# A change to a kernel

A Trainium2 kernel in raw Bass. Each change is traced through the code before it is run; then its result is given, and at the end why.

## The inputs

From the reference program:

~~~python
kernel_name = 'mk_adj_resnorm_d4_adj_r2_b6daa0'
~~~

The reference program's inputs, by name, type and shape:

~~~text
x: float32 [32, 256, 384]
adj: bool [32, 256, 256]
L0_gnn_W: float32 [12, 384, 32]
L0_gnn_b: float32 [32]
L0_gnn_w_src: float32 [12, 32, 1]
L0_gnn_w_dst: float32 [12, 32, 1]
L0_gnn_H_w: float32 [384, 384]
L0_gnn_H_b: float32 [384]
L1_gnn_Wq: float32 [384, 384]
L1_gnn_bq: float32 [384]
L1_gnn_Wk: float32 [384, 384]
L1_gnn_bk: float32 [384]
L1_gnn_Wv: float32 [384, 384]
L1_gnn_bv: float32 [384]
L1_gnn_Wf: float32 [384, 384]
L1_gnn_bf: float32 [384]
L2_gnn_Wq: float32 [384, 384]
L2_gnn_bq: float32 [384]
L2_gnn_Wk: float32 [384, 384]
L2_gnn_bk: float32 [384]
L2_gnn_Wv: float32 [384, 384]
L2_gnn_bv: float32 [384]
L2_gnn_Wf: float32 [384, 384]
L2_gnn_bf: float32 [384]
L3_gnn_Wq: float32 [384, 384]
L3_gnn_bq: float32 [384]
L3_gnn_Wk: float32 [384, 384]
L3_gnn_bk: float32 [384]
L3_gnn_Wv: float32 [384, 384]
L3_gnn_bv: float32 [384]
L3_gnn_Wf: float32 [384, 384]
L3_gnn_bf: float32 [384]
~~~

## The kernel

This version passes the check below. Parts that the changes do not touch are left out, as marked.

~~~python
import concourse.bass as bass
from concourse import mybir
from contextlib import ExitStack
F32 = mybir.dt.float32
F32R = mybir.dt.float32r
BF16 = mybir.dt.bfloat16
U8 = mybir.dt.uint8
ALU = mybir.AluOpType
ACT = mybir.ActivationFunctionType
P = 128
B, N, D = 32, 256, 384
NT = N // P
DC = D // P
# ... lines 14 to 16 left out
GAT_HEADS, GAT_DIM = 12, 32
HEADS, HEAD_DIM = 6, 64
# ... lines 19 to 23 left out
def at(per_unit, half, u, n):
    return half * (2 * per_unit) + (u * per_unit + n + START)
def start(eng, *sems):
    for s in sems:
        eng.sem_inc(s, START)
def f32(ap):
    return ap.bitcast(F32)
def every_slot(eng, first, slot):
    last = first + (HALVES - 1)
# ... lines 33 to 41 left out
def behind(cur, prev, heads, j, lag):
    unit, h = (cur, j - lag) if j >= lag else (prev, j - lag + heads)
    return (*unit, h) if unit else None
def held(eng, sem, value, passed):
    eng.wait_ge(sem, value)
    eng.sem_inc(passed, 1)
def product(pe, out, a, b, first=True, last=True):
# ... lines 49 to 57 stand in the diff
        def sem(name):
            return ctx.enter_context(nc.semaphore("g_" + name))
        x_sb = [sb(f"x{p}", [P, NT, D]) for p in range(2)]
        adj_sb = [sb(f"adj{p}", [P, NT, N], U8) for p in range(2)]
        mask = [sb(f"mask{p}", [P, NT, N], BF16) for p in range(2)]
        w_stage = sb("w_stage", [P, 2, DC, D])
        w_hi, w_lo = sb("w_hi", [P, 2, DC, D], F32R), sb("w_lo", [P, 2, DC, D], F32R)
        sd_stage = sb("sd_stage", [P, DC, P])
        sd_hi, sd_lo = sb("sd_hi", [P, DC, P], F32R), sb("sd_lo", [P, DC, P], F32R)
        b_sb = sb("b", [P, D])
        hb_stage, hb_hi, hb = sb("hb_stage", [2 * 32, D]), sb("hb_hi", [2 * 32, D], F32R), sb("hb", [2 * 32, D], F32R)
        ones = sb("ones", [2 * 32, P], F32R)
# ... lines 70 to 76 stand in the diff
        xt_hi, xt_lo = sb("xt_hi", [P, DC, N], F32R), sb("xt_lo", [P, DC, N], F32R)
# ... lines 78 to 91 stand in the diff
        residual = [sb(f"residual{p}", [P, NT, D]) for p in range(2)]
        mix = sb("mix", [P, NT, D])
        stats = sb("stats", [P, NT, 6])
        mv = sb("mv", [P, NT, 2])
# ... lines 96 to 98 left out
        z_ps = [ctx.enter_context(nc.psum_tensor(f"g_z{i}", [P, NT, N], F32)) for i in range(2)]
        pt_ps = [ctx.enter_context(nc.psum_tensor(f"g_pt{i}", [P, NT, N], F32)) for i in range(2)]
        cx_ps = [ctx.enter_context(nc.psum_tensor(f"g_cx{i}", [P, 512], F32)) for i in range(2)]
        pj_ps = [ctx.enter_context(nc.psum_tensor(f"g_pj{i}", [P, 512], F32)) for i in range(2)]
        passed = sem("passed")
# ... lines 104 to 110 stand in the diff
        pj_hi = sem("pj_hi")
        hi_copied = sem("hi_copied")
        pj_read = sem("pj_read")
# ... lines 114 to 120 stand in the diff
        gated, summed, bn, aggr = sem("gated"), sem("summed"), sem("bn"), sem("aggr")
        var_eps, rstd_done, ln_done = sem("var_eps"), sem("rstd_done"), sem("ln_done")
        X, H, TT, G, SD, LAST = 0, 2, 4, 6, 7, 8
        ALL = tuple(range(DC))
        PE_PLAN = {0: [(X, ALL)], 1: [], 2: [(X + 1, ALL)], 3: [(H, (0, 1))], 4: [(H, (2,))], 5: [(H + 1, (0, 1))], 6: [(H + 1, (2,))],
                   7: [(TT, ALL)], 8: [(TT + 1, ALL)], 9: [(G, ALL)], 10: [(SD, ALL)], 11: [(LAST, ALL)]}
        PLAN = {j: k for j, made in PE_PLAN.items() for k, chunks in made if DC - 1 in chunks}
# ... lines 128 to 140 stand in the diff
        block = ctx.enter_context(nc.Block())
        @block.sync
        def _(sp):
            def load(half, u):
                s = half * 2 + u
                sp.dma_start(x_sb[u][:, :, :], x[bass.ds(s, 1), :, :].rearrange("o (t p) d -> p (o t) d", p=P)).then_inc(x_loaded[u], 16)
                sp.dma_start(adj_sb[u][:, :, :], adj[bass.ds(s, 1), :, :].rearrange("o (t p) d -> p (o t) d", p=P)).then_inc(x_loaded[u], 16)
            def store(half, u):
                held(sp, ln_done, at(NT, half, u, NT), passed)
# ... lines 150 to 156 stand in the diff
            load_att_weights(sp, att_w, 0, att_w_stage, att_w_loaded)
            def load_again(half, u):
                held(sp, x_used, at(1, half, u, 1), passed)
# ... lines 160 to 171 left out
            for u in range(2):
                sp.wait_ge(stored[u], 16 * HALVES + START)
        @block.gpsimd
# ... lines 175 to 182 stand in the diff
                held(pool, x_loaded[u], half * 32 + 32, passed)
                pool.tensor_scalar(mask[u][:, :, :], adj_sb[u][:, :, :], -1.0, -MASKED_GAT, ALU.add, ALU.mult).then_inc(mask_ready, 1)
            def inverse_std(half, u, eps):
                held(pool, aggr, at(NT, half, u, NT), passed)
# ... lines 187 to 189 left out
            def add_bias(half, u):
                for t in range(NT):
                    pool.wait_ge(back_read, at(NT, half, u, t + 1))
                    last = pool.tensor_tensor(cx[:, t, :], cx[:, t, :], b_sb[:, :], ALU.add)
                last.then_inc(ctx_bias, 1)
            def total(half, u):
                held(pool, gated, at(1, half, u, 1), passed)
                pool.tensor_tensor(mix[:, :, :], mix[:, :, :], residual[u][:, :, :], ALU.add).then_inc(summed, 1)
            def share_of_x(half, u):
                pool.wait_ge(summed, at(1, half, u, -1))
                held(pool, gate_done, at(NT, half, u, NT), passed)
# ... lines 201 to 203 left out
            def layer_norm(half, u):
                pool.wait_ge(stored[u], half * 16 + START)
                held(pool, rstd_done, at(1, half, u, 1), passed)
                for t in range(NT):
                    pool.tensor_scalar(out_sb[u][:, t, :], mix[:, t, :], mv[:, t, 0:1], rstd[:, t:t + 1], ALU.subtract, ALU.mult).then_inc(ln_done, 1)
            def slot(cur, nxt, prev):
                for j in range(GAT_HEADS):
# ... lines 211 to 217 left out
                        total(*prev)
                    if prev and j == 11:
                        inverse_std(*prev, 4 * EPS)
# ... lines 221 to 234 stand in the diff
            act.activation(hb_hi[:, :], hb_stage[:, :], ACT.Identity).then_inc(w_hi_done, 1)
# ... lines 236 to 242 stand in the diff
                if k == SD:
                    act.activation(sd[u][:, :], ps[:, 0:N], ACT.Identity).then_inc(pj_hi, 1)
# ... lines 245 to 256 stand in the diff
                act.wait_ge(gated, at(1, half, u, -1))
                act.wait_ge(pj_made, step(half, u, k) + 1)
                act.activation(gate[u][:, t, :], pj_bank(k)[:, 0:D], ACT.Tanh, scale=0.5).then_inc(gate_done, 1)
            def slot(cur, nxt, prev):
                for j in range(GAT_HEADS):
                    if cur:
                        act.wait_ge(scores, at(GAT_HEADS, *cur, j + 1))
                        act.wait_ge(exped, at(GAT_HEADS, *cur, j - 2))
                        act.activation(v_sb[:, j % 3], z_ps[j % 2][:, :, :], ACT.Relu, scale=-0.8).then_inc(lrelu, 1)
                    if head := behind(cur, prev, GAT_HEADS, j, 1):
                        half, u, h = head
                        act.wait_ge(maxed, at(GAT_HEADS, half, u, h + 1))
                        act.wait_ge(transposed, at(GAT_HEADS, half, u, h - 3))
                        for t in range(NT):
                            last = act.activation(exps[:, h % 4, t, :], v_sb[:, h % 3, t, :], ACT.Exp, scale=-1.0,
                                                  bias=nmax[:, u, h, t:t + 1], accum_out=sums[:, u, h, t:t + 1])
# ... lines 273 to 289 stand in the diff
                    if nxt and PLAN.get(j) in (G, LAST):
                        gate_tanh(*nxt, PLAN[j])
# ... lines 292 to 299 stand in the diff
            for m in range(2):
                dve.wait_ge(w_hi_done, m + 1)
                dve.tensor_tensor(w_lo[:, m], w_stage[:, m], f32(w_hi[:, m]), ALU.subtract).then_inc(w_split, 1)
            dve.wait_ge(w_hi_done, 3)
            dve.tensor_tensor(sd_lo[:, :, :], sd_stage[:, :, :], f32(sd_hi[:, :, :]), ALU.subtract).then_inc(w_split, 1)
            dve.wait_ge(w_hi_done, 4)
            dve.tensor_tensor(hb[32:64, :], hb_stage[32:64, :], f32(hb_hi[32:64, :]), ALU.subtract).then_inc(w_split, 1)
            def lo_of_step(half, u, k):
                ps = pj_bank(k)
                if k in COPY_STEPS:
                    hi, lo, first = (xt_hi, xt_lo, X) if k < H else (tt_hi, tt_lo, TT)
                    cols = slice((k - first) * P, (k - first + 1) * P)
                    src = ps[:, 0:D].rearrange("p (c n) -> p c n", c=DC)
                    dve.wait_ge(pj_made, step(half, u, k) + 1)
                    dve.tensor_copy(hi[:, :, cols], src).then_inc(hi_copied, 1)
# ... lines 315 to 331 stand in the diff
            def divide(half, u, t):
                dve.wait_ge(inverted, at(1, half, u, 1))
                dve.wait_ge(back_made, at(NT, half, u, t + 1))
                dve.tensor_tensor(cx[:, t, :].rearrange("p (h e) -> p h e", e=GAT_DIM),
                                  back_bank[:, 0:D].rearrange("p (h e) -> p h e", e=GAT_DIM),
                                  recs[:, u, :, t].unsqueeze(2).to_broadcast([P, GAT_HEADS, GAT_DIM]), ALU.mult).then_inc(back_read, 1)
            def elu_argument(half, u):
                dve.wait_ge(ctx_bias, at(1, half, u, 1))
                dve.tensor_scalar(ce[:, :, :], cx[:, :, :], 0.0, None, ALU.min).then_inc(ctx_min, 1)
            def elu_and_gate(half, u):
                dve.wait_ge(ctx_exp, at(1, half, u, 1))
                dve.scalar_tensor_tensor(cx[:, :, :], ce[:, :, :], -1.0, cx[:, :, :], ALU.add, ALU.max).then_inc(elu_done, 1)
                dve.wait_ge(elu_done, at(1, half, u, 1))
                dve.wait_ge(ln_done, at(NT, half, u, 0))
                dve.scalar_tensor_tensor(mix[:, :, :], gate[u][:, :, :], 1.0, cx[:, :, :], ALU.add, ALU.mult).then_inc(gated, 1)
            def statistics(half, u):
                dve.wait_ge(summed, at(1, half, u, 1))
                for t in range(NT):
                    dve.bn_stats(stats[:, t, :], mix[:, t, :]).then_inc(bn, 1)
                for t in range(NT):
                    held(dve, bn, at(NT, half, u, t + 1), passed)
                    dve.bn_aggr(mv[:, t, :], stats[:, t, :]).then_inc(aggr, 1)
            def slot(cur, nxt, prev):
                for j in range(GAT_HEADS):
                    if cur:
                        held(dve, lrelu, at(GAT_HEADS, *cur, j + 1), passed)
# ... lines 358 to 361 left out
                        last.then_inc(maxed, 1)
                    if prev and j - 1 in BACK_PLAN:
                        divide(*prev, BACK_PLAN[j - 1])
                    if prev and j == 9:
# ... lines 366 to 375 stand in the diff
                        elu_argument(*prev)
                    if prev and j == 11:
                        statistics(*prev)
            every_slot(dve, 0, slot)
        @block.tensor
        def _(pe):
            start(pe, pj_made, back_made, scores, transposed, contexts)
            def make_step(half, u, k, chunks):
                ps = pj_bank(k)
                if chunks[0] == 0:
                    if k == X:
                        pe.wait_ge(pj_read, reads(half, u, SD) - len(READ_STEPS))
                    elif k == TT:
                        pe.wait_ge(back_read, at(NT, half, u, -NT))
# ... lines 390 to 397 stand in the diff
                    for c in chunks:
                        last = pe.transpose(ps[:, c * P:(c + 1) * P], x_sb[u][:, t, c * P:(c + 1) * P], ident[:, :])
                elif k in (H, H + 1, G, LAST):
                    m = 0 if k in (H, H + 1) else 1
                    t = 0 if k in (H, G) else 1
                    rows = slice(t * P, (t + 1) * P)
                    for c in chunks:
                        last = product(pe, ps[:, 0:D], (xt_hi[:, c, rows], xt_lo[:, c, rows]), (w_hi[:, m, c, :], w_lo[:, m, c, :]),
                                       first=c == 0, last=m == 0 and c == DC - 1)
                    if m == 1 and DC - 1 in chunks:
                        last = pe.matmul(ps[:, 0:D], ones[:, :], hb[:, :], start=False, stop=True)
                elif k in (TT, TT + 1):
                    t = k - TT
                    for c in chunks:
                        last = pe.transpose(ps[:, c * P:(c + 1) * P], th[:, t, c * P:(c + 1) * P], ident[:, :])
                else:
                    for c in chunks:
                        last = product(pe, ps[:, 0:N], (sd_hi[:, c, :], sd_lo[:, c, :]), (tt_hi[:, c, :], tt_lo[:, c, :]),
# ... lines 416 to 418 left out
            def make_back(half, u, t, cur, nxt):
                if t == 0:
                    pe.wait_ge(ctx_read, at(GROUPS, half, u, GROUPS))
                    if nxt:
                        pe.wait_ge(pj_read, reads(*nxt, X + 1))
                    else:
# ... lines 425 to 433 stand in the diff
                        half, u = cur
                        if j == 0:
                            pe.wait_ge(pj_read, reads(half, u, SD))
                            pe.wait_ge(mask_ready, at(1, half, u, 1))
                        pe.wait_ge(maxed, at(GAT_HEADS, half, u, j - 1))
                        for t in range(NT):
                            z = z_ps[j % 2][:, t, :]
                            pe.matmul(z, sel_dst[:, j, :], sd[u][:, :], start=True, stop=False)
                            pe.matmul(z, sd[u][:, t * P:(t + 1) * P], sel_src[:, j, :], start=False, stop=False)
                            last = pe.matmul(z, ident_bf[:, :], mask[u][:, t, :], start=False, stop=True)
                        last.then_inc(scores, 1)
                    for k, chunks in PE_PLAN[j] if nxt else ():
                        make_step(*nxt, k, chunks)
# ... lines 447 to 472 stand in the diff
            every_slot(pe, 0, slot)
def attention_phase(nc, y, adj, w, b_col, b_row, ident_dram, w_stage, w_loaded):
    STEPS = 7
    Q, K, V, O = range(4)
    with ExitStack() as ctx:
        def sb(name, shape, dt=F32):
            return ctx.enter_context(nc.sbuf_tensor("a_" + name, shape, dt))
        def sem(name):
            return ctx.enter_context(nc.semaphore("a_" + name))
        x_sb = [sb(f"x{p}", [P, NT, D]) for p in range(2)]
        adj_sb = [sb(f"adj{p}", [P, NT, N], U8) for p in range(2)]
        mask = [sb(f"mask{p}", [P, NT, N]) for p in range(2)]
# ... lines 485 to 487 left out
        ident = sb("ident", [P, P])
        half_neg = sb("half_neg", [P, NT])
        xt_hi, xt_lo = sb("xt_hi", [P, DC, N], F32R), sb("xt_lo", [P, DC, N], F32R)
        qk_hi = [sb(f"qk_hi{p}", [P, DC, 2, N], F32R) for p in range(2)]
        qk_lo = [sb(f"qk_lo{p}", [P, DC, 2, N], F32R) for p in range(2)]
        v = sb("v", [P, NT, D])
        v_split_sb = [sb(f"v_split{p}", [P, NT, HEADS, P], F32R) for p in range(2)]
        logits = sb("logits", [P, 2, NT, N])
        probs = sb("probs", [P, 4, NT, N])
# ... lines 497 to 499 left out
        pt_hi, pt_lo = sb("pt_hi", [P, 2, NT, N], F32R), sb("pt_lo", [P, 2, NT, N], F32R)
        moved = sb("moved", [P, N])
        ct = sb("ct", [P, N])
        ct_hi, ct_lo = sb("ct_hi", [P, DC, N], F32R), sb("ct_lo", [P, DC, N], F32R)
# ... lines 504 to 510 left out
        s_ps = [ctx.enter_context(nc.psum_tensor(f"a_s{i}", [P, NT, N], F32)) for i in range(2)]
        pt_ps = [ctx.enter_context(nc.psum_tensor(f"a_pt{i}", [P, NT, N], F32)) for i in range(2)]
        cx_ps = [ctx.enter_context(nc.psum_tensor(f"a_cx{i}", [P, 512], F32)) for i in range(2)]
# ... lines 514 to 518 left out
        half_ready = sem("half_ready")
# ... lines 520 to 522 left out
        pj_hi = sem("pj_hi")
        pj_read = sem("pj_read")
        v_read = sem("v_read")
        back_made, back_read = sem("back_made"), sem("back_read")
        v_hi_done, v_split = sem("v_hi_done"), sem("v_split")
        scores, maxed, exped = sem("scores"), sem("maxed"), sem("exped")
        inverted, normed = sem("inverted"), sem("normed")
        transposed, pt_hi_done, pt_split = sem("transposed"), sem("pt_hi_done"), sem("pt_split")
        contexts, ct_moved, ct_added = sem("contexts"), sem("ct_moved"), sem("ct_added")
        ct_hi_done, ct_split = sem("ct_hi_done"), sem("ct_split")
        bn, aggr, var_eps, rstd_done, ln_done = sem("bn"), sem("aggr"), sem("var_eps"), sem("rstd_done"), sem("ln_done")
        X, C, VS = 0, 2, 5
        HI_STEPS = VS
        BACK_AT = VS + 1
        PLAN = {0: X, 2: C + 1, 3: C + 2, 4: VS}
        LATE_PLAN = {0: X + 1, 1: C, 5: VS + 1}
        BACK_PLAN, LATE_BACK_PLAN = {5: 1}, {4: 0}
        T_LAG, C_LAG = 2, 3
# ... lines 541 to 544 left out
        def back_bank(u, t):
# ... lines 546 to 548 left out
        def rows_of(s):
            return slice(s * HEAD_DIM, (s + 1) * HEAD_DIM)
# ... lines 551 to 558 left out
        def _(sp):
            def load(pair, u):
                sp.dma_start(x_sb[u][:, :, :], samples(pair, u)).then_inc(x_loaded[u], 16)
                sp.dma_start(adj_sb[u][:, :, :], adj[bass.ds(pair * 2 + u, 1), :, :].rearrange("o (t p) d -> p (o t) d", p=P)).then_inc(x_loaded[u], 16)
            def load_biases(layer):
                sp.dma_start(bc_stage[:, :, :], b_col[bass.ds(layer, 1), :, :].rearrange("o p n -> p (o n)").rearrange("p (m c) -> p m c", m=3)).then_inc(bias_loaded, 16)
                sp.dma_start(br_stage[:, :], b_row[bass.ds(layer, 1), :].rearrange("o n -> (o n)").partition_broadcast(P)).then_inc(bias_loaded, 16)
# ... lines 566 to 586 left out
            sp.dma_start(ident[:, :], ident_dram).then_inc(ident_loaded, 16)
# ... lines 588 to 590 left out
            with sp.Fori(0, LAYERS - 1) as layer:
# ... lines 592 to 594 left out
                load_att_weights(sp, w, layer + 1, w_stage, w_loaded)
# ... lines 596 to 600 left out
        def _(pool):
            start(pool, mask_ready, x_biased, v_split, rstd_done, var_eps, ln_done)
            pool.memset(half_neg[:, :], -0.5).then_inc(half_ready, 1)
            pool.wait_ge(half_ready, 1)
            def make_mask(half, u, prev):
                if prev:
                    pool.wait_ge(maxed, at(HEADS, *prev, HEADS))
                held(pool, x_loaded[u], half * 32 + 32, passed)
                pool.tensor_scalar(mask[u][:, :, :], adj_sb[u][:, :, :], -1.0, -NEG * HEAD_DIM ** 0.5, ALU.add, ALU.mult).then_inc(mask_ready, 1)
            def add_output_bias(half, u):
                pool.wait_ge(pj_made, step(half, u, C))
                pool.wait_ge(back_read, at(NT, half, u, -NT))
# ... lines 613 to 615 left out
            def low_v(half, u, t):
                pool.wait_ge(v_hi_done, at(NT, half, u, t + 1))
                src = v[:, t, :].rearrange("p (h two d) -> p h two d", two=2, d=HEAD_DIM)
                for s in range(2):
                    hi, lo = v_parts(u, t, s)
# ... lines 621 to 627 left out
            def layer_norm(half, u):
                pool.wait_ge(stored[u], half * 16 + START)
                held(pool, rstd_done, at(1, half, u, 1), passed)
                for t in range(NT):
                    pool.tensor_scalar(out_sb[u][:, t, :], mix[:, t, :], mv[:, t, 0:1], rstd[:, t:t + 1], ALU.subtract, ALU.mult).then_inc(ln_done, 1)
# ... lines 633 to 648 left out
        def _(act):
            start(act, pj_hi, v_read, v_hi_done, exped, pt_hi_done, ct_moved, ct_hi_done)
            def copy_v(half, u, t):
                act.wait_ge(pj_made, step(half, u, VS + t) + 1)
                act.wait_ge(v_split, at(NT, half, u, 0))
                act.activation(v[:, t, :], pj_bank(u, VS + t)[:, 0:D], ACT.Identity).then_inc(v_read, 1)
            def hi_of_v(half, u, t):
                act.wait_ge(v_read, at(NT, half, u, t + 1))
                src = v[:, t, :].rearrange("p (h two d) -> p h two d", two=2, d=HEAD_DIM)
# ... lines 658 to 660 left out
            def hi_of_step(half, u, k):
                ps = pj_bank(u, k)
                act.wait_ge(pj_made, step(half, u, k) + 1)
                if k < C:
                    cols = slice((k - X) * P, (k - X + 1) * P)
                    act.activation(xt_hi[:, :, cols], ps[:, 0:D].rearrange("p (c n) -> p c n", c=DC), ACT.Identity).then_inc(pj_hi, 1)
                else:
# ... lines 668 to 670 left out
                    last.then_inc(pj_hi, 1)
            def begin(layer):
                act.wait_ge(w_loaded, layer * 16 + 16)
                act.wait_ge(back_made, layer * (NT * B) + START)
                for m in range(4):
                    act.activation(w_hi[:, m], w_stage[:, m], ACT.Identity).then_inc(w_hi_done, 1)
                act.wait_ge(b_ready, layer + 1)
            def slot(cur, nxt, prev):
                for j in range(HEADS):
                    if nxt and j - 1 in LATE_PLAN:
                        hi_of_step(*nxt, LATE_PLAN[j - 1])
                    if head := behind(cur, prev, HEADS, j, 1):
                        half, u, h = head
                        i = (HEADS * u + h) % 4
                        act.wait_ge(maxed, at(HEADS, half, u, h + 1))
# ... lines 686 to 689 left out
                        last.then_inc(exped, 1)
# ... lines 691 to 694 left out
                    if head := behind(cur, prev, HEADS, j, T_LAG):
                        half, u, h = head
                        act.wait_ge(transposed, at(HEADS, half, u, h + 1))
                        act.wait_ge(contexts, at(HEADS, half, u, h - 1))
                        act.activation(pt_hi[:, h % 2], pt_ps[h % 2][:, :, :], ACT.Identity).then_inc(pt_hi_done, 1)
                    head = behind(cur, prev, HEADS, j, C_LAG + 1)
                    if head and head[2] % 2 == 1:
# ... lines 702 to 704 left out
                        act.wait_ge(back_made, at(NT, half, u, 0))
                        act.activation(ct_hi[:, c, :], ct[:, :], ACT.Identity, bias=bc[:, V, c:c + 1]).then_inc(ct_hi_done, 1)
                    head = behind(cur, prev, HEADS, j, C_LAG)
                    if head and head[2] % 2 == 1:
                        half, u, h = head
                        c = h // 2
                        act.wait_ge(contexts, at(HEADS, half, u, h + 1))
# ... lines 712 to 722 left out
        def _(dve):
            start(dve, pj_read, back_read, maxed, inverted, normed, pt_split, ct_added, ct_split, bn, aggr)
            def lo_of_step(half, u, k):
                ps = pj_bank(u, k)
                dve.wait_ge(pj_hi, at(HI_STEPS, half, u, k + 1))
                if k < C:
                    cols = slice((k - X) * P, (k - X + 1) * P)
                    dve.tensor_tensor(xt_lo[:, :, cols], ps[:, 0:D].rearrange("p (c n) -> p c n", c=DC), f32(xt_hi[:, :, cols]), ALU.subtract).then_inc(pj_read, 1)
                else:
# ... lines 732 to 735 left out
                    last.then_inc(pj_read, 1)
            def normalise(half, u, h):
                dve.wait_ge(exped, at(HEADS, half, u, h + 1))
                dve.reciprocal(recs[:, u, h, :], sums[:, u, h, :]).then_inc(inverted, 1)
                dve.wait_ge(inverted, at(HEADS, half, u, h + 1))
# ... lines 741 to 743 left out
            def begin(layer):
                dve.wait_ge(w_loaded, layer * 16 + 16)
# ... lines 746 to 752 left out
                for m in range(4):
                    dve.wait_ge(w_hi_done, layer * 4 + m + 1)
                    dve.tensor_tensor(w_lo[:, m], w_stage[:, m], f32(w_hi[:, m]), ALU.subtract).then_inc(w_split, 1)
            def add_back(half, u, t):
                dve.wait_ge(x_biased, at(1, half, u, 1))
                dve.wait_ge(ln_done, at(NT, half, u, 0))
                dve.wait_ge(back_made, at(NT, half, u, t + 1))
                dve.tensor_tensor(mix[:, t, :], back_bank(u, t)[:, 0:D], residual[u][:, t, :], ALU.add).then_inc(back_read, 1)
            def statistics(half, u):
                for t in range(NT):
                    dve.wait_ge(back_read, at(NT, half, u, t + 1))
                    dve.bn_stats(stats[:, t, :], mix[:, t, :]).then_inc(bn, 1)
                for t in range(NT):
                    held(dve, bn, at(NT, half, u, t + 1), passed)
                    dve.bn_aggr(mv[:, t, :], stats[:, t, :]).then_inc(aggr, 1)
            def slot(cur, nxt, prev):
                for j in range(HEADS):
                    if nxt and LATE_PLAN.get(j - 1) == X + 1:
                        lo_of_step(*nxt, X + 1)
                    if cur:
# ... lines 773 to 781 left out
                        last.then_inc(maxed, 1)
# ... lines 783 to 786 left out
                    if head := behind(cur, prev, HEADS, j, 1):
                        normalise(*head)
                    pair = behind(cur, prev, HEADS, j, C_LAG + 1)
                    pair = pair if pair and pair[2] % 2 == 1 else None
                    if pair:
# ... lines 792 to 795 left out
                        for s in range(2):
                            rows = rows_of(s)
                            last = dve.tensor_tensor(ct[rows, :], cx_ps[(3 * u + c) % 2][rows, s * N:(s + 1) * N], moved[rows, :], ALU.add)
# ... lines 799 to 803 left out
                    if head := behind(cur, prev, HEADS, j, T_LAG):
                        half, u, h = head
                        dve.wait_ge(pt_hi_done, at(HEADS, half, u, h + 1))
                        dve.tensor_tensor(pt_lo[:, h % 2], pt_ps[h % 2][:, :, :], f32(pt_hi[:, h % 2]), ALU.subtract).then_inc(pt_split, 1)
                    if pair:
# ... lines 809 to 811 left out
                        dve.scalar_tensor_tensor(ct_lo[:, c, :], ct[:, :], bc[:, V, c:c + 1], f32(ct_hi[:, c, :]), ALU.add, ALU.subtract).then_inc(ct_split, 1)
# ... lines 813 to 816 left out
        def _(pe):
            def make_step(half, u, k, prev):
                ps = pj_bank(u, k)
                if k in (X, X + 1):
                    pe.wait_ge(v_read, at(NT, half, u, k - X - 1))
                    if k == X and prev:
                        pe.wait_ge(back_read, at(NT, *prev, 0))
                else:
                    pe.wait_ge(pj_read, at(HI_STEPS, half, u, k if k == C else k - 1))
                    if k == BACK_AT:
                        pe.wait_ge(back_read, at(NT, half, u, -3))
                if k < C:
                    t = k - X
                    pe.wait_ge(x_loaded[u], half * 32 + 32)
                    for c in range(DC):
                        last = pe.transpose(ps[:, c * P:(c + 1) * P], x_sb[u][:, t, c * P:(c + 1) * P], ident[:, :])
                elif k < VS:
                    cols = slice((k - C) * P, (k - C + 1) * P)
                    for m in (Q, K):
                        for c in range(DC):
                            last = product(pe, ps[:, m * N:(m + 1) * N], (w_hi[:, m, c, cols], w_lo[:, m, c, cols]), (xt_hi[:, c, :], xt_lo[:, c, :]),
                                           first=c == 0, last=c == DC - 1)
                else:
                    rows = slice((k - VS) * P, (k - VS + 1) * P)
                    for c in range(DC):
                        last = product(pe, ps[:, 0:D], (xt_hi[:, c, rows], xt_lo[:, c, rows]), (w_hi[:, V, c, :], w_lo[:, V, c, :]),
                                       first=c == 0, last=c == DC - 1)
                last.then_inc(pj_made, 1)
            def make_back(half, u, t, cur, nxt):
                if t == 0:
                    pe.wait_ge(ct_split, at(DC, half, u, DC))
                if nxt:
                    pe.wait_ge(pj_read, at(HI_STEPS, *nxt, HI_STEPS))
                    pe.wait_ge(v_read, at(NT, *nxt, t))
                else:
                    pe.wait_ge(v_read, at(NT, *(cur or (half, u)), NT))
                    pe.wait_ge(back_read, at(NT, half, u, 0))
                rows = slice(t * P, (t + 1) * P)
                for c in range(DC):
                    last = product(pe, back_bank(u, t)[:, 0:D], (ct_hi[:, c, rows], ct_lo[:, c, rows]), (w_hi[:, O, c, :], w_lo[:, O, c, :]),
                                   first=c == 0, last=c == DC - 1)
                last.then_inc(back_made, 1)
            def begin(layer):
                pe.wait_ge(w_split, layer * 4 + 4)
                pe.wait_ge(back_read, layer * (NT * B) + START)
            def slot(cur, nxt, prev):
                for j in range(HEADS):
                    if cur:
                        half, u = cur
                        if j == 0:
                            pe.wait_ge(pj_read, at(HI_STEPS, half, u, HI_STEPS))
                        pe.wait_ge(maxed, at(HEADS, half, u, j - 1))
                        c, rows = j // 2, rows_of(j % 2)
                        for t in range(NT):
                            nodes = slice(t * P, (t + 1) * P)
                            last = product(pe, s_ps[j % 2][:, t, :], (qk_hi[u][rows, c, Q, nodes], qk_lo[u][rows, c, Q, nodes]),
                                           (qk_hi[u][rows, c, K, :], qk_lo[u][rows, c, K, :]))
# ... lines 874 to 878 left out
                    if head := behind(cur, prev, HEADS, j, T_LAG):
                        half, u, h = head
                        i = (HEADS * u + h) % 4
                        pe.wait_ge(normed, at(HEADS, half, u, h + 1))
                        pe.wait_ge(pt_split, at(HEADS, half, u, h - 1))
                        for t in range(NT):
                            for kt in range(NT):
                                last = pe.transpose(pt_ps[h % 2][:, kt, t * P:(t + 1) * P], probs[:, i, t, kt * P:(kt + 1) * P], ident[:, :])
                        last.then_inc(transposed, 1)
                    if head := behind(cur, prev, HEADS, j, C_LAG):
                        half, u, h = head
                        c = h // 2
                        pe.wait_ge(pt_split, at(HEADS, half, u, h + 1))
# ... lines 892 to 895 left out
                        cols = slice(h % 2 * N, (h % 2 + 1) * N)
                        for kt in range(NT):
                            for part in (pt_lo, pt_hi):
                                last = pe.matmul(cx_ps[(3 * u + c) % 2][:, cols], v_split_sb[u][:, kt, h, :], part[:, h % 2, kt, :],
                                                 start=kt == 0 and part is pt_lo, stop=kt == NT - 1 and part is pt_hi)
                        last.then_inc(contexts, 1)
# ... lines 902 to 904 left out
                        make_back(*prev, LATE_BACK_PLAN[j], cur, nxt)
            start(pe, pj_made, back_made, scores, transposed, contexts)
            pe.wait_ge(ident_loaded, 16)
# ... lines 908 to 918 stand in the diff
    import concourse.bacc as bacc
    from concourse.bass_utils import run_bass_kernel_spmd
    a = {name: np.asarray(value) for name, value in inputs.items()}
    def rows_in(mats):
        return np.ascontiguousarray(np.stack([m.reshape(DC, P, -1) for m in mats]).transpose(2, 0, 1, 3))
    w_heads = a["L0_gnn_W"].transpose(1, 0, 2).reshape(D, D)
    w_sd = np.zeros((D, P), np.float32)
    for h in range(GAT_HEADS):
        rows = slice(h * GAT_DIM, (h + 1) * GAT_DIM)
        for q, name in enumerate(("L0_gnn_w_dst", "L0_gnn_w_dst", "L0_gnn_w_src", "L0_gnn_w_src")):
            w_sd[rows, 32 * q + h] = a[name][h, :, 0]
    sel = np.zeros((P, 2, GAT_HEADS), np.float32)
    for h in range(GAT_HEADS):
        for q in range(4):
            sel[32 * q + h, q // 2, h] = 1.0
    names = [f"L{layer}_gnn_" for layer in range(1, LAYERS + 1)]
    arrays = {
        "x": np.ascontiguousarray(a["x"]),
        "adj": np.ascontiguousarray(a["adj"]),
        "gat_w": rows_in([w_heads, a["L0_gnn_H_w"].T]),
        "gat_sd": rows_in([w_sd])[:, 0],
        "gat_b": np.tile(a["L0_gnn_b"], GAT_HEADS),
        "gat_hb": np.concatenate([np.tile(np.concatenate([a["L0_gnn_H_b"][None], np.zeros((31, D), np.float32)]), (2, 1))]),
        "att_w": np.stack([rows_in([a[n + m] for m in ("Wq", "Wk", "Wv", "Wf")]).reshape(P, -1) for n in names]),
        "att_b_col": np.stack([rows_in([a[n + m].reshape(D, 1) for m in ("bq", "bk", "bv")]).reshape(P, -1) for n in names]),
# ... lines 944 to 950 stand in the diff
    drams = [nc.dram_tensor(n, v.shape, mybir.dt.from_np(v.dtype), kind="ExternalInput").ap() for n, v in arrays.items()]
    y = nc.dram_tensor("y", (B, N, D), F32, kind="ExternalOutput").ap()
    build(nc, *drams, y)
    return run_bass_kernel_spmd(nc, [arrays], core_ids=[0]).results[0]["y"]
~~~

## The check

Each version is built for the chip and then run in the instruction-level simulator with its race detector on. The run must end, and the outputs must be finite and agree with the reference within bounds. A version can fail by a data race, a semaphore race, a deadlock, NaN or inf, wrong values, a read of memory that it has not written, or a refusal by the build. The simulator fills memory that was never written with NaN and refuses most reads of bytes that still belong to an earlier tile.

## Change 1, to the kernel above

~~~diff
--- before.py
+++ after.py
@@ -49,9 +49,11 @@
     pe.matmul(out, a[1], b[0], start=first, stop=False)
     pe.matmul(out, a[0], b[1], start=False, stop=False)
     return pe.matmul(out, a[0], b[0], start=False, stop=last)
-def gat_phase(nc, x, adj, y, w, w_sd, b_row, hb_rows, ident_dram, sel_dram, fold_dram, att_w, att_w_stage, att_w_loaded):
+def gat_phase(nc, x, adj, y, w, w_sd, b_row, hb_rows, ident_dram, sel_dram, att_w, att_w_stage, att_w_loaded):
     STEPS = 9
-    GROUPS = GAT_HEADS // 2
+    QUAD = P // GAT_DIM
+    GROUPS = GAT_HEADS // QUAD
+    PT_BUFS = 2 * QUAD
     with ExitStack() as ctx:
         def sb(name, shape, dt=F32):
             return ctx.enter_context(nc.sbuf_tensor("g_" + name, shape, dt))
@@ -70,7 +72,6 @@
         ident = sb("ident", [P, P])
         ident_bf = sb("ident_bf", [P, P], BF16)
         sel = sb("sel", [P, 2, GAT_HEADS])
-        fold = sb("fold", [P, 2 * GAT_DIM])
         sel_dst = sb("sel_dst", [P, GAT_HEADS, P], F32R)
         sel_src = sb("sel_src", [P, GAT_HEADS, N], F32R)
         half_neg = sb("half_neg", [P, NT])
@@ -78,14 +79,14 @@
         th = sb("th", [P, NT, D])
         tt_hi, tt_lo = sb("tt_hi", [P, DC, N], F32R), sb("tt_lo", [P, DC, N], F32R)
         sd = [sb(f"sd{p}", [P, N], F32R) for p in range(2)]
-        h_split = [sb(f"h_split{p}", [P, NT, GAT_HEADS, P], F32R) for p in range(2)]
+        h_sb = [sb(f"h{p}", [P, NT, D]) for p in range(2)]
         gate = [sb(f"gate{p}", [P, NT, D]) for p in range(2)]
         v_sb = sb("v", [P, 3, NT, N])
         exps = sb("exps", [P, 4, NT, N])
         nmax = sb("nmax", [P, 2, GAT_HEADS, NT])
         sums = sb("sums", [P, 2, GAT_HEADS, NT])
         recs = sb("recs", [P, 2, GAT_HEADS, NT])
-        pt_hi, pt_lo = sb("pt_hi", [P, 3, NT, N], F32R), sb("pt_lo", [P, 3, NT, N], F32R)
+        pt_sb = sb("pt_copy", [P, PT_BUFS, NT, N])
         ct = [sb(f"ct{p}", [P, GROUPS, N]) for p in range(2)]
         cx = sb("cx", [P, NT, D])
         ce = sb("ce", [P, NT, D])
@@ -104,7 +105,7 @@
         x_loaded = [sem(f"x_loaded{p}") for p in range(2)]
         stored = [sem(f"stored{p}") for p in range(2)]
         consts_loaded = sem("consts_loaded")
-        consts_ready, zeros_ready, half_ready = sem("consts_ready"), sem("zeros_ready"), sem("half_ready")
+        consts_ready, half_ready = sem("consts_ready"), sem("half_ready")
         w_hi_done, w_split, hb_ready = sem("w_hi_done"), sem("w_split"), sem("hb_ready")
         mask_ready, x_share, x_used = sem("mask_ready"), sem("x_share"), sem("x_used")
         pj_made = sem("pj_made")
@@ -114,7 +115,9 @@
         back_made, back_read = sem("back_made"), sem("back_read")
         scores, lrelu, maxed = sem("scores"), sem("lrelu"), sem("maxed")
         exped, inverted = sem("exped"), sem("inverted")
-        transposed, pt_hi_done, pt_split = sem("transposed"), sem("pt_hi_done"), sem("pt_split")
+        transposed = sem("transposed")
+        pt_even_read, pt_odd_read = sem("pt_even_read"), sem("pt_odd_read")
+        pt_read = [pt_even_read, pt_odd_read]
         contexts, ctx_read, ctx_bias, ctx_min, ctx_exp, elu_done = (
             sem("contexts"), sem("ctx_read"), sem("ctx_bias"), sem("ctx_min"), sem("ctx_exp"), sem("elu_done"))
         gate_done = sem("gate_done")
@@ -128,13 +131,17 @@
         BACK_PLAN = {4: 0, 5: 1}
         BANK = {X: 0, X + 1: 1, H: 0, H + 1: 0, TT: 1, TT + 1: 0, G: 1, SD: 0, LAST: 1}
         HI_STEPS = {H: 1, H + 1: 2, SD: 3}
-        READ_STEPS = {X: 1, X + 1: 2, H: 3, H + 1: 4, TT: 5, TT + 1: 6, SD: 7}
+        READ_STEPS = {X: 1, X + 1: 2, TT: 3, TT + 1: 4, SD: 5}
         COPY_STEPS = {X: 1, X + 1: 2, TT: 3, TT + 1: 4}
-        T_LAG, C_LAG = 2, 4
+        T_LAG, C_LAG = 2, 3
         def step(half, u, k):
             return at(STEPS, half, u, k)
         def reads(half, u, k):
             return at(len(READ_STEPS), half, u, READ_STEPS[k])
+        def evictions(half, u, h):
+            return at(GAT_HEADS // 2, half, u, h // 2 + 1)
+        def pt_slot(u, h):
+            return (GAT_HEADS * u + h) % PT_BUFS
         def pj_bank(k):
             return pj_ps[BANK[k]]
         back_bank = pj_ps[1]
@@ -150,7 +157,7 @@
                 sp.dma_start(y[bass.ds(half * 2 + u, 1), :, :].rearrange("o (t p) d -> p (o t) d", p=P), out_sb[u][:, :, :]).then_inc(stored[u], 16)
             start(sp, *stored)
             load(0, 0)
-            for tile, source in ((ident, ident_dram), (sel, sel_dram), (fold, fold_dram), (w_stage, w), (sd_stage, w_sd), (hb_stage, hb_rows)):
+            for tile, source in ((ident, ident_dram), (sel, sel_dram), (w_stage, w), (sd_stage, w_sd), (hb_stage, hb_rows)):
                 sp.dma_start(tile[:], source).then_inc(consts_loaded, 16)
             sp.dma_start(b_sb[:, :], b_row.partition_broadcast(P)).then_inc(consts_loaded, 16)
             load(0, 1)
@@ -175,8 +182,6 @@
         def _(pool):
             start(pool, mask_ready, x_share, x_used, ctx_bias, summed, rstd_done, var_eps, ln_done)
             pool.memset(half_neg[:, :], -0.5).then_inc(half_ready, 1)
-            for p in range(2):
-                pool.memset(f32(h_split[p][:, :, :, :]), 0.0).then_inc(zeros_ready, 1)
             def make_mask(half, u, prev):
                 if prev:
                     pool.wait_ge(scores, at(GAT_HEADS, *prev, GAT_HEADS))
@@ -221,14 +226,10 @@
                         layer_norm(*prev)
             pool.wait_ge(half_ready, 1)
             every_slot(pool, 0, slot)
-        def parts(u, t):
-            g = h_split[u][:, t, :, :].rearrange("p (c b) n -> p c (b n)", b=2)
-            firsts = (0, P + 2 * GAT_DIM)
-            return [(g[:, :, f:f + GAT_DIM], g[:, :, f + GAT_DIM:f + 2 * GAT_DIM]) for f in firsts]
         @block.scalar
         def _(act):
-            start(act, pj_hi, lrelu, exped, pt_hi_done, ctx_read, ctx_exp, gate_done)
-            act.wait_ge(consts_loaded, 7 * 16)
+            start(act, pj_hi, lrelu, exped, pt_even_read, ctx_read, ctx_exp, gate_done)
+            act.wait_ge(consts_loaded, 6 * 16)
             for m in range(2):
                 act.activation(w_hi[:, m], w_stage[:, m], ACT.Identity).then_inc(w_hi_done, 1)
             act.activation(sd_hi[:, :, :], sd_stage[:, :, :], ACT.Identity).then_inc(w_hi_done, 1)
@@ -236,7 +237,6 @@
             act.wait_ge(w_hi_done, 4)
             act.activation(hb[0:32, :], hb_hi[0:32, :], ACT.Identity)
             act.activation(ones[:, :], hb_stage[:, 0:P], ACT.Identity, scale=0.0, bias=1.0).then_inc(hb_ready, 1)
-            act.wait_ge(zeros_ready, 2)
             def hi_of_step(half, u, k, prev):
                 ps = pj_bank(k)
                 act.wait_ge(pj_made, step(half, u, k) + 1)
@@ -245,12 +245,9 @@
                     return
                 t = k - H
                 act.activation(th[:, t, :], ps[:, 0:D], ACT.Tanh)
-                src = ps[:, 0:D].rearrange("p (c b e) -> p c b e", b=2, e=GAT_DIM)
                 if prev:
-                    act.wait_ge(contexts, at(GAT_HEADS, *prev, GAT_HEADS))
-                for b, (hi, _) in enumerate(parts(u, t)):
-                    last = act.activation(hi, src[:, :, b, :], ACT.Identity)
-                last.then_inc(pj_hi, 1)
+                    act.wait_ge(contexts, at(GROUPS, *prev, GROUPS))
+                act.activation(h_sb[u][:, t, :], ps[:, 0:D], ACT.Identity).then_inc(pj_hi, 1)
             def gate_tanh(half, u, k):
                 t = 0 if k == G else 1
                 act.wait_ge(x_used, at(1, half, u, -1))
@@ -273,17 +270,19 @@
                         last.then_inc(exped, 1)
                     if nxt and PLAN.get(j) in HI_STEPS:
                         hi_of_step(*nxt, PLAN[j], prev)
-                    if head := behind(cur, prev, GAT_HEADS, j, T_LAG):
+                    head = behind(cur, prev, GAT_HEADS, j, T_LAG)
+                    if head and head[2] % 2 == 0:
                         half, u, h = head
                         act.wait_ge(transposed, at(GAT_HEADS, half, u, h + 1))
-                        act.wait_ge(contexts, at(GAT_HEADS, half, u, h - 2))
-                        act.activation(pt_hi[:, h % 3], pt_ps[h % 2][:, :, :], ACT.Identity).then_inc(pt_hi_done, 1)
-                    head = behind(cur, prev, GAT_HEADS, j, C_LAG)
-                    if head and head[2] % 2 == 1:
-                        half, u, h = head
-                        c = h // 2
-                        act.wait_ge(contexts, at(GAT_HEADS, half, u, h + 1))
-                        act.activation(ct[u][:, c, :], cx_ps[c % 2][:, 0:N], ACT.Identity).then_inc(ctx_read, 1)
+                        act.wait_ge(contexts, at(GROUPS, half, u, h // QUAD - 1))
+                        act.activation(pt_sb[:, pt_slot(u, h)], pt_ps[0][:, :, :], ACT.Identity).then_inc(pt_even_read, 1)
+                    head = behind(cur, prev, GAT_HEADS, j, C_LAG + 1)
+                    if head and head[2] % QUAD == QUAD - 1:
+                        half, u, h = head
+                        g = h // QUAD
+                        act.wait_ge(contexts, at(GROUPS, half, u, g + 1))
+                        act.wait_ge(back_made, at(NT, half, u, -NT))
+                        act.activation(ct[u][:, g, :], cx_ps[(GROUPS * u + g) % 2][:, 0:N], ACT.Identity).then_inc(ctx_read, 1)
                     if prev and j == 8:
                         act.wait_ge(ctx_min, at(1, *prev, 1))
                         act.activation(ce[:, :, :], ce[:, :, :], ACT.Exp).then_inc(ctx_exp, 1)
@@ -292,8 +291,8 @@
             every_slot(act, 0, slot)
         @block.vector
         def _(dve):
-            start(dve, pj_read, hi_copied, back_read, maxed, inverted, pt_split, ctx_min, elu_done, gated, bn, aggr)
-            dve.wait_ge(consts_loaded, 7 * 16)
+            start(dve, pj_read, hi_copied, back_read, maxed, inverted, pt_odd_read, ctx_min, elu_done, gated, bn, aggr)
+            dve.wait_ge(consts_loaded, 6 * 16)
             dve.tensor_copy(ident_bf[:, :], ident[:, :])
             dve.tensor_copy(sel_dst[:, :, :], sel[:, 0, :].unsqueeze(2).to_broadcast([P, GAT_HEADS, P]))
             dve.tensor_copy(sel_src[:, :, :], sel[:, 1, :].unsqueeze(2).to_broadcast([P, GAT_HEADS, N])).then_inc(consts_ready, 1)
@@ -315,17 +314,11 @@
                     dve.wait_ge(hi_copied, at(len(COPY_STEPS), half, u, COPY_STEPS[k]))
                     dve.tensor_tensor(lo[:, :, cols], src, f32(hi[:, :, cols]), ALU.subtract).then_inc(pj_read, 1)
                     return
-                dve.wait_ge(pj_hi, at(len(HI_STEPS), half, u, HI_STEPS[k]))
-                if k in (H, H + 1):
-                    src = ps[:, 0:D].rearrange("p (c b e) -> p c b e", b=2, e=GAT_DIM)
-                    for b, (hi, lo) in enumerate(parts(u, k - H)):
-                        last = dve.tensor_tensor(lo, src[:, :, b, :], f32(hi), ALU.subtract)
-                    last.then_inc(pj_read, 1)
-                elif k == SD:
-                    for q in (1, 3):
-                        rows = slice(32 * q, 32 * q + 32)
-                        last = dve.tensor_tensor(sd[u][rows, :], ps[rows, 0:N], f32(sd[u][rows, :]), ALU.subtract)
-                    last.then_inc(pj_read, 1)
+                dve.wait_ge(pj_hi, at(len(HI_STEPS), half, u, HI_STEPS[SD]))
+                for q in (1, 3):
+                    rows = slice(32 * q, 32 * q + 32)
+                    last = dve.tensor_tensor(sd[u][rows, :], ps[rows, 0:N], f32(sd[u][rows, :]), ALU.subtract)
+                last.then_inc(pj_read, 1)
             def invert(half, u):
                 dve.wait_ge(exped, at(GAT_HEADS, half, u, GAT_HEADS))
                 dve.reciprocal(recs[:, u, :, :], sums[:, u, :, :]).then_inc(inverted, 1)
@@ -366,10 +359,12 @@
                         elu_and_gate(*prev)
                     if nxt and PLAN.get(j) in READ_STEPS:
                         lo_of_step(*nxt, PLAN[j])
-                    if head := behind(cur, prev, GAT_HEADS, j, T_LAG):
-                        half, u, h = head
-                        dve.wait_ge(pt_hi_done, at(GAT_HEADS, half, u, h + 1))
-                        dve.tensor_tensor(pt_lo[:, h % 3], pt_ps[h % 2][:, :, :], f32(pt_hi[:, h % 3]), ALU.subtract).then_inc(pt_split, 1)
+                    head = behind(cur, prev, GAT_HEADS, j, T_LAG)
+                    if head and head[2] % 2 == 1:
+                        half, u, h = head
+                        dve.wait_ge(transposed, at(GAT_HEADS, half, u, h + 1))
+                        dve.wait_ge(contexts, at(GROUPS, half, u, h // QUAD - 1))
+                        dve.tensor_copy(pt_sb[:, pt_slot(u, h)], pt_ps[1][:, :, :]).then_inc(pt_odd_read, 1)
                     if prev and j == 2:
                         invert(*prev)
                     if prev and j == 7:
@@ -390,8 +385,12 @@
                         pe.wait_ge(pj_hi, at(len(HI_STEPS), half, u, HI_STEPS[H + 1]))
                     elif k in (X + 1, LAST):
                         pe.wait_ge(gate_done, at(NT, half, u, 0 if k == X + 1 else 1))
+                    elif k in (H + 1, TT + 1):
+                        pe.wait_ge(pj_hi, at(len(HI_STEPS), half, u, HI_STEPS[{H + 1: H, TT + 1: H + 1}[k]]))
+                        if k == H + 1:
+                            pe.wait_ge(pj_read, reads(half, u, X + 1))
                     else:
-                        pe.wait_ge(pj_read, reads(half, u, {H: X, H + 1: H, TT + 1: H + 1, G: TT, SD: TT + 1}[k]))
+                        pe.wait_ge(pj_read, reads(half, u, {H: X, G: TT, SD: TT + 1}[k]))
                 if k in (X, X + 1):
                     t = k - X
                     pe.wait_ge(x_loaded[u], half * 32 + 32)
@@ -425,9 +424,21 @@
                         pe.wait_ge(gate_done, at(NT, *(cur or (half, u)), NT))
                 else:
                     pe.wait_ge(back_read, at(NT, half, u, t))
-                for c in range(GROUPS):
-                    last = pe.matmul(back_bank[:, c * 2 * GAT_DIM:(c + 1) * 2 * GAT_DIM], ct[u][:, c, t * P:(t + 1) * P], fold[:, :], start=True, stop=True)
+                for g in range(GROUPS):
+                    last = pe.transpose(back_bank[:, g * P:(g + 1) * P], ct[u][:, g, t * P:(t + 1) * P], ident[:, :])
                 last.then_inc(back_made, 1)
+            def four_contexts(half, u, last_head):
+                g = last_head // QUAD
+                pe.wait_ge(pt_even_read, evictions(half, u, last_head - 1))
+                pe.wait_ge(pt_odd_read, evictions(half, u, last_head))
+                pe.wait_ge(ctx_read, at(GROUPS, half, u, g - 1))
+                for kt in range(NT):
+                    for i in range(QUAD):
+                        h = g * QUAD + i
+                        cols = slice(h * GAT_DIM, (h + 1) * GAT_DIM)
+                        last = pe.matmul(cx_ps[(GROUPS * u + g) % 2][i * GAT_DIM:(i + 1) * GAT_DIM, 0:N], h_sb[u][:, kt, cols], pt_sb[:, pt_slot(u, h), kt, :],
+                                         start=kt == 0, stop=kt == NT - 1)
+                last.then_inc(contexts, 1)
             def slot(cur, nxt, prev):
                 for j in range(GAT_HEADS):
                     if cur:
@@ -447,26 +458,17 @@
                     if head := behind(cur, prev, GAT_HEADS, j, T_LAG):
                         half, u, h = head
                         pe.wait_ge(exped, at(GAT_HEADS, half, u, h + 1))
-                        pe.wait_ge(pt_split, at(GAT_HEADS, half, u, h - 1))
+                        pe.wait_ge(pt_read[h % 2], evictions(half, u, h - 2))
                         for t in range(NT):
                             for kt in range(NT):
                                 last = pe.transpose(pt_ps[h % 2][:, kt, t * P:(t + 1) * P], exps[:, h % 4, t, kt * P:(kt + 1) * P], ident[:, :])
                         last.then_inc(transposed, 1)
-                    if head := behind(cur, prev, GAT_HEADS, j, C_LAG):
-                        half, u, h = head
-                        c = h // 2
-                        pe.wait_ge(pt_split, at(GAT_HEADS, half, u, h + 1))
-                        if h % 2 == 0:
-                            pe.wait_ge(ctx_read, at(GROUPS, half, u, c - 1))
-                        for kt in range(NT):
-                            for part in (pt_lo, pt_hi):
-                                last = pe.matmul(cx_ps[c % 2][:, 0:N], h_split[u][:, kt, h, :], part[:, h % 3, kt, :],
-                                                 start=h % 2 == 0 and kt == 0 and part is pt_lo,
-                                                 stop=h % 2 == 1 and kt == NT - 1 and part is pt_hi)
-                        last.then_inc(contexts, 1)
+                    head = behind(cur, prev, GAT_HEADS, j, C_LAG)
+                    if head and head[2] % QUAD == QUAD - 1:
+                        four_contexts(*head)
                     if prev and j in BACK_PLAN:
                         make_back(*prev, BACK_PLAN[j], cur, nxt)
-            pe.wait_ge(consts_loaded, 7 * 16)
+            pe.wait_ge(consts_loaded, 6 * 16)
             pe.wait_ge(consts_ready, 1)
             pe.wait_ge(w_split, 4)
             pe.wait_ge(hb_ready, 1)
@@ -908,11 +910,11 @@
             layers(pe, begin, slot)
 def load_att_weights(sp, w, layer, w_stage, w_loaded):
     sp.dma_start(w_stage[:, :, :, :], w[bass.ds(layer, 1), :, :].rearrange("o p n -> p (o n)").rearrange("p (m c n) -> p m c n", m=4, c=DC)).then_inc(w_loaded, 16)
-def build(nc, x, adj, gat_w, gat_sd, gat_b, gat_hb, att_w, att_b_col, att_b_row, ident, sel, fold, y):
+def build(nc, x, adj, gat_w, gat_sd, gat_b, gat_hb, att_w, att_b_col, att_b_row, ident, sel, y):
     with ExitStack() as ctx:
         w_stage = ctx.enter_context(nc.sbuf_tensor("w_stage", [P, 4, DC, D], F32))
         w_loaded = ctx.enter_context(nc.semaphore("w_loaded"))
-        gat_phase(nc, x, adj, y, gat_w, gat_sd, gat_b, gat_hb, ident, sel, fold, att_w, w_stage, w_loaded)
+        gat_phase(nc, x, adj, y, gat_w, gat_sd, gat_b, gat_hb, ident, sel, att_w, w_stage, w_loaded)
         attention_phase(nc, y, adj, att_w, att_b_col, att_b_row, ident, w_stage, w_loaded)
 def kernel(**inputs):
     import numpy as np
@@ -944,7 +946,6 @@
         "att_b_row": np.stack([a[n + "bf"] for n in names]),
         "ident": np.eye(P, dtype=np.float32),
         "sel": sel,
-        "fold": np.kron(np.eye(2), np.tile(np.eye(GAT_DIM), (2, 1))).astype(np.float32),
     }
     arrays = {n: np.ascontiguousarray(v) for n, v in arrays.items()}
     nc = bacc.Bacc("TRN2", target_bir_lowering=False, num_devices=1)
~~~

### Trace

1. The diff, in order.
   - Constants: `GROUPS` becomes 12 // 4 = 3, with new `QUAD = 4` and `PT_BUFS = 8`.
   - Buffers: `fold`, `h_split`, `pt_hi` and `pt_lo` go. `h_sb` (fp32, two) and `pt_sb` (fp32, 8 slots) come.
   - Semaphores: `zeros_ready`, `pt_hi_done` and `pt_split` go. `pt_even_read` and `pt_odd_read` come.
   - `READ_STEPS` has 5 entries, `C_LAG` is 3, and `evictions` and `pt_slot` are new.
   - Sync: the `fold` load goes.
   - Pool: the zero memsets go.
   - Scalar: H steps write `h_sb`. It evicts even heads from `pt_ps[0]` and reads `cx_ps` per group of four.
   - Vector: no low part for H. It copies odd heads out of `pt_ps[1]`.
   - Tensor: new waits for H+1 and TT+1, transposes in `make_back`, and `four_contexts` writing 32-partition strips.
   - Host: `fold` is removed from `build` and `arrays`.

2. Constants loaded. `ident, sel, w_stage, sd_stage, hb_stage` make five DMAs, and `b_sb` makes six. The three printed waits ask for `6 * 16`, so all are reachable. `zeros_ready` protected only `h_split`, which is gone.

3. Space. `h_split` was 2 x 12288 bytes per partition, and `h_sb` is 2 x 3072. The hi/lo pair was 12288, and `pt_sb` is 16384. The total shrinks.

4. Does `pj_read` still count right? Vector runs `lo_of_step` for k in `READ_STEPS`: X, X+1, TT, TT+1, SD, which are five increments matching 1 to 5. `PLAN` gives them at j = 0, 2, 7, 8, 10. X waits for `reads(SD) - 5`, the previous unit's SD. `pj_hi` still has three increments: H, H+1, SD.

5. Projection bank 0 holds X, H, H+1, TT+1, SD. H waits for `pj_read` of X. H+1 overwrites H, whose only reader is now Scalar. Both the tanh and the copy precede or carry `.then_inc(pj_hi, 1)`, and PE waits for `HI_STEPS[H]`. H+1 also needs columns 128:256 of `xt_hi` and `xt_lo`, formerly implied by `pj_read` of H. The added `pe.wait_ge(pj_read, reads(half, u, X + 1))` supplies that. TT+1 waits for `pj_hi` of H+1, covering both the bank and `th` tile 1. SD waits for TT+1.

6. Bank 1. X+1 waits for `gate_done` of the earlier LAST, `make_back` waits for X+1's read, TT waits for `back_read` at -NT and for `pj_hi` of H+1, and G waits for TT's read. Each overwrite has its reader's increment.

7. Is `h_sb` complete before PE reads it? Both tiles are signalled by `pj_hi` H+1, which PE waited for in TT of that unit at j = 7 of the preceding slot. `four_contexts` comes later on the same queue. Rewriting `h_sb[u]` for unit U must follow the contexts of U-2, which is `prev`. The line is `act.wait_ge(contexts, at(GROUPS, *prev, GROUPS))`, and group 2 of `prev` is issued at j = 2, before H finishes at j = 4.

8. `pt_ps` reuse. `evictions(h)` is 6 per unit plus h // 2 + 1. For h = 0, -2 // 2 + 1 = 0; for h = 1, -1 // 2 + 1 = 0; both mean all of the previous unit. For h = 2 the count is 1, head 0 evicted; for h = 11 it is 5, head 9 evicted. `pt_read[h % 2]` picks the right engine, and each engine raises its own semaphore by START in `start`.

9. `pt_sb` slots. Unit u=0 uses 0..7 then 0..3. Unit u=1 starts at 12 % 8 = 4: heads 0..3 in 4..7, 4..7 in 0..3, 8..11 in 4..7. The next half begins at 0, since 24 % 8 = 0. A slot is reused 8 heads later, two groups on. The writers wait for `contexts` at `h // QUAD - 1`, so groups through g-2 are finished. For g = 0 that is the previous unit's group 1. Both evicting engines carry this wait.

10. Is a group read before its last eviction? For last head 3, PE waits for even reads `evictions(2)` = 2 (heads 0, 2) and odd reads `evictions(3)` = 2 (heads 1, 3). For last head 11 both are 6. All four slots are written.

11. `cx_ps` alternates by (3u + g) % 2: 0,1,0 then 1,0,1, then 0 again. PE waits for `ctx_read` at g-1, so the group two back is read. Scalar waits for `contexts` at g+1 before reading. Rewriting `ct[u]` waits for `back_made` at -NT, where unit U-2 is transposed.

12. Are four accumulations in one bank legal? Outputs are partitions 0, 32, 64, 96, each 32 wide, with `start=kt == 0`. Per the Trainium skill's PSUM page, a start clears bits over the bank times the quadrants written, so strips in different quadrants do not clear each other. Contraction is 128 partitions for all, hence one row tile; its TensorE page lists output starts 0/32/64/96. Operands are plain fp32 on both sides: [128, 32] stationary, [128, 256] moving. The strips cover all 128 partitions of the [P, N] read.

13. Layout. `ct` partition 32i + e holds head 4g + i. Its transpose lands at column 128g + 32i + e = 32h + e, as `divide` reads it. Three transposes fill 384 columns, all of `[:, 0:D]`. With `h_sb` stationary, the result is h^T times the transposed exponentials, features by nodes, as before. Fp32 products replace the split pairs.

14. Deadlock, first cur trip and beyond. PE j=2 transposes head 0 (needs exp at Scalar j=1); Scalar j=2 evicts it. PE j=3 transposes head 1; Vector j=3 evicts it. PE j=5 transposes head 3; Vector j=5 evicts it. PE j=6 runs group 0, and Scalar reads it at j = 7. Group 1: PE j=10, Scalar j=11. Group 2: PE j=2 of the next slot, Scalar j=3, `make_back` at j=4 and 5, divides at Vector j=5 and 6. Each wait points to an earlier j, or to work already issued in the same j.

15. Could the new H+1 wait cycle? PE j=5 needs Scalar's H work at j=4. That needs `pj_made` of H (PE j=4, before the transposes) and contexts from PE j=2. Scalar j=4 needs scores 4 and `maxed` of head 3, available by then. Head 8's eviction at j=10 needs one group, made at j=6. In the drain slot, `behind` gives `prev` for small j and None afterwards; four contexts of head 11 still runs at j=2.

16. Lost transitive order. Vector formerly saw Scalar's exps through `pt_hi_done`. It rewrites `nmax[u]` after `lrelu` of the current head, which follows the exps of U-2 on Scalar. `sums` is rewritten after `maxed` waits that follow Vector's `invert` two units back. `xt` and `tt` rewrites wait for `pj_made`, issued by PE after the old products. Nothing relied only on a removed wait. Lines 358 to 361 and 211 to 217 are left out, so they are not judged.

17. Weighing. The riskiest new access is the 32-row write at partition 96 in a shared bank; quadrant-wise clearing and the `ctx_read` wait close it. The residual doubt is a builder rule on fp32 column strips. The buffer and bank reuses traced have closing waits. The forecast is a pass.

Verdict before the run: it passes the check (chance of passing: 87 in 100).

### Result

The version passed the check. It also gave the right result on a Trainium2 chip.

## Why change 1 passed

A near version failed with a data race:

~~~text
RaceCondition: Single-core race (core 0)
READ(g_xt_lo) without proper synchronization with prior op WRITE(g_xt_lo) which is DVE instruction #11, but this READ is only synchronized with DVE instructions through #9.
Prior Instruction I-2915 : DVE TensorTensor wait:S[g_hi_copied]>=6 out=[dt.float32r@g_xt_lo_set+128:[[768, 128], [256, 3], [1, 128]]] in=[dt.float32@g_pj1_set:[[512, 128], [1, 384]], dt.float32@g_xt_hi_set+128:[[768, 128], [256, 3], [1, 128]]] op=AluOpType.subtract  update:S[g_pj_read]++1
[cut]
~~~

From that version to this one:

~~~diff
--- before.py
+++ after.py
@@ -388,4 +388,6 @@
                     elif k in (H + 1, TT + 1):
                         pe.wait_ge(pj_hi, at(len(HI_STEPS), half, u, HI_STEPS[{H + 1: H, TT + 1: H + 1}[k]]))
+                        if k == H + 1:
+                            pe.wait_ge(pj_read, reads(half, u, X + 1))
                     else:
                         pe.wait_ge(pj_read, reads(half, u, {H: X, G: TT, SD: TT + 1}[k]))
~~~

The easiest break is the second projection step, `H + 1`. It multiplies rows 128:256 of `xt_hi` and `xt_lo`, which Vector fills from step `X + 1`. The old wait on `pj_read` of `H` covered this, because Vector raised that count only after its `X + 1` work. The change takes `H` out of `READ_STEPS`, so the step waits on `pj_hi`. Scalar raises `pj_hi` after waiting on `pj_made`, which says nothing about Vector's low part.

`pe.wait_ge(pj_read, reads(half, u, X + 1))` restores the order. That increment sits on the `tensor_tensor` that writes `lo[:, :, cols]`, and that instruction itself waits for `hi_copied`, so both halves are covered.

The near version lacks only those two added lines. Its message names Vector instruction I-2915, a subtract writing `g_xt_lo_set+128` from `g_pj1_set` and updating `g_pj_read`. Offset 128 and bank 1 identify `X + 1`. The cut message does not name the reader, but the two lines that cure the race act only before the `H + 1` product, the first to read those columns. It was synchronized with Vector only through #9, while the write is #11.

The deciding rule is in the code and the message: a matmul that reads what another engine wrote needs a wait, directly or through another engine's wait, that reaches the writing instruction's own increment, or that of a later compute instruction or drain of the same engine, as the old wait on `pj_read` of `H` did.

The trace in hindsight. The forecast was right, and step 5 decided it: it names columns 128:256 and the added `pj_read` wait. Step 16's "Nothing relied only on a removed wait" is false. The `H + 1` read of `xt_lo` relied on `pj_read` of `H`, and the passing version holds only because a new wait for `X + 1` replaces it, as step 5 had found. The counts in steps 3, 4, 8, 9, 11 and 14 recount correctly. Step 16 rests partly on left-out lines, which it admits. The simulator pass settles step 17's doubt about the builder and fp32 column strips; the correct chip run shows that these strips gave the right result there.

To carry over. When a wait moves from one engine's semaphore to another's, list every buffer the old count covered through the first engine's program order, not just the bank being reused, and find a remaining wait that reaches each buffer's last writer.
